# A change to a kernel

A Trainium2 kernel in Tile. Each change is traced through the code before it is run; then its result is given, and at the end why.

## The inputs

The reference program's inputs, by name, type and shape:

~~~text
x: float32 [16, 256, 28, 28]
L0_conv_centroids1: float32 [256, 16, 9]
L0_conv_wsub1: float32 [256, 9, 256]
L0_conv_bn1_gamma: float32 [256]
L0_conv_bn1_beta: float32 [256]
L0_conv_bn1_mean: float32 [256]
L0_conv_bn1_var: float32 [256]
L0_conv_centroids2: float32 [256, 16, 9]
L0_conv_wsub2: float32 [256, 9, 256]
L0_conv_bn2_gamma: float32 [256]
L0_conv_bn2_beta: float32 [256]
L0_conv_bn2_mean: float32 [256]
L0_conv_bn2_var: float32 [256]
L0_conv_se_w1: float32 [256, 16]
L0_conv_se_b1: float32 [16]
L0_conv_se_w2: float32 [16, 256]
L0_conv_se_b2: float32 [256]
~~~

## The kernel

This version passes the check below. Parts that the changes do not touch are left out, as marked.

~~~python
from contextlib import ExitStack
import concourse.bass as bass
import concourse.tile as tile
from concourse import mybir
from concourse.masks import make_block_diagonal
from concourse._compat import with_exitstack
F32 = mybir.dt.float32
I32 = mybir.dt.int32
U32 = mybir.dt.uint32
AF = mybir.ActivationFunctionType
ALU = mybir.AluOpType
AX = mybir.AxisListType
PSUM = bass.MemoryType.PSUM
DRAM = bass.MemoryType.DRAM
P = 128
H = W = 28
HW = H * W
PW = 30
NPAD = PW * PW
RT = 14
N = RT * W
PTW = RT * PW
K = 16
S = 9
NS = 9
NST = 18
# ... lines 27 to 38 stand in the diff
@with_exitstack
def kernel_body(
    ctx: ExitStack,
    tc: tile.TileContext,
    x: bass.AP,
    wd1: bass.AP,
    cwa1: bass.AP,
    cwb1: bass.AP,
    ws1: bass.AP,
    sk2: bass.AP,
    ks2: bass.AP,
    wsub2: bass.AP,
    konst: bass.AP,
    nhalf: bass.AP,
    ids: bass.AP,
    vec: bass.AP,
    se_w1: bass.AP,
    se_b1: bass.AP,
    se_w2: bass.AP,
    out: bass.AP,
):
    nc = tc.nc
    B, C, _ = x.shape
    NB = C // P
    RED = se_w1.shape[1]
    const = ctx.enter_context(tc.tile_pool(name="const", bufs=1))
    dram = ctx.enter_context(tc.tile_pool(name="dram", bufs=1, space=DRAM))
    small = ctx.enter_context(tc.tile_pool(name="small", bufs=2))
    p_acc = ctx.enter_context(tc.tile_pool(name="p_acc", bufs=1, space=PSUM))
    p_ring = ctx.enter_context(tc.tile_pool(name="p_ring", bufs=7, space=PSUM))
    gmat = const.tile([P, P], F32, name="gmat")
    make_block_diagonal(nc, gmat, 8)
    ctx.enter_context(tc.manual_schedule())
    def bank(name):
# ... lines 73 to 82 stand in the diff
    d_sk = dram.tile([C, S * K], F32, name="d_sk")
    d_ks = dram.tile([C, S * K], F32, name="d_ks")
    d_wa = dram.tile([2 * C, 4 * C], F32, name="d_wa")
    d_wb = dram.tile([C, C], F32, name="d_wb")
    d_sc = dram.tile([1, C], F32, name="d_sc")
    d_fl = dram.tile([1, 1], I32, name="d_fl")
# ... lines 89 to 96 stand in the diff
        t = io.tile([P, NB, HW], F32, tag="xt", name="xt")
        (eng or nc.sync).dma_start(t, x[b].rearrange("(b p) n -> p b n", p=P))
        xs[b] = t
    load_x(0)
    def load(ap, name, eng=None):
        t = const.tile(list(ap.shape), ap.dtype, name=name)
        (eng or nc.sync).dma_start(t, ap)
        return t
    wts = {}
    def load_wd(l, hh, eng=None):
        t = wpool.tile([P, 4, 4, 32], F32, tag=f"wd{hh}", name=f"wd{hh}")
        src = wd1 if l is None else d_wd[l]
        (eng or nc.sync).dma_start(t.rearrange("p a b c -> p (a b c)"), src[:, 512 * hh : 512 * hh + 512])
        wts["wd", hh] = t
    def load_cw(l, hh, eng=None):
        for n, src in (("cwa", cwa1 if l == 0 else d_cwa), ("cwb", cwb1 if l == 0 else d_cwb)):
            t = wpool.tile([P, 4, 4, 32], F32, tag=f"{n}{hh}", name=f"{n}{hh}")
            (eng or nc.sync).dma_start(t.rearrange("p a b c -> p (a b c)"), src[:, 512 * hh : 512 * hh + 512])
            wts[n, hh] = t
    def load_ws(l, hh, eng=None):
        t = wpool.tile([P, NS, C], F32, tag=f"ws{hh}", name=f"ws{hh}")
        eng = eng or nc.sync
        if l == 0:
            eng.dma_start(t, ws1[:, NS * hh : NS * hh + NS, :])
        else:
# ... lines 122 to 141 stand in the diff
    kbias = kst[:, 16:48]
# ... lines 143 to 167 stand in the diff
            sh = const.tile([P, NB], F32, name=f"bnsh{l}")
            rsqrt(sc, va, BN_EPS, NB)
            nc.vector.tensor_mul(sc, sc, ga)
            nc.vector.tensor_mul(sh, mu, sc)
            nc.vector.tensor_sub(sh, be, sh)
            bn.append((sc, sh))
    cst = const.tile([P, 64], F32, name="cst")
    def center(wf, n):
        for c0 in range(0, n, 384):
            w = min(384, n - c0)
            sq = rpool.tile([P, N], F32, tag="xy", name="sq")
            nc.vector.tensor_mul(sq[:, :w], wf[:, c0 : c0 + w], wf[:, c0 : c0 + w])
            ps = bank("sqp")
            nc.tensor.matmul(ps[:, :w], lhsT=nhalf_sb, rhs=sq[:, :w], start=True, stop=True)
            nc.vector.tensor_add(wf[:, c0 : c0 + w], wf[:, c0 : c0 + w], ps[:, :w])
        g = wf.rearrange("p (g k) -> p g k", k=K)
        nc.vector.tensor_reduce(cst[:, : n // K], g, axis=AX.X, op=ALU.add)
        nc.vector.tensor_scalar_mul(cst[:, : n // K], cst[:, : n // K], 1.0 / K)
        nc.vector.tensor_sub(g, g, cst[:, : n // K].unsqueeze(2).to_broadcast([P, n // K, K]))
    nrm = const.tile([P, B + 1, 3, NB], F32, name="nrm")
    gst = {}
    def gn_stats(b, k):
        if k == 0:
            gst[b] = (
                small.tile([P, NB, 2, 6], F32, name="gn_st"),
                small.tile([P, NB, 2], F32, name="gn_mv"),
            )
        st, mv = gst[b]
        for i in range(2):
            nc.vector.bn_stats(st[:, k, i, :], xs[b][:, k, i * (HW // 2) : (i + 1) * (HW // 2)])
        nc.vector.bn_aggr(mv[:, k, :], st[:, k])
    def gn_mean(b):
        st, mv = gst[b]
        ps = bank("gnp")[:, : 2 * NB]
        nc.tensor.matmul(ps, lhsT=gmat, rhs=mv.rearrange("p b t -> p (b t)"), start=True, stop=True)
        gm = small.tile([P, NB, 2], F32, name="gn_gm")
        nc.vector.tensor_copy(gm.rearrange("p b t -> p (b t)"), ps)
        dv = small.tile([P, NB], F32, name="gn_dv")
# ... lines 206 to 208 left out
    def gn_var(b):
        gm, dv = gst.pop(b)
        ps = bank("gnp")[:, :NB]
        nc.tensor.matmul(ps, lhsT=gmat, rhs=dv, start=True, stop=True)
        var = small.tile([P, NB], F32, name="gn_var")
        nc.vector.tensor_add(var, gm[:, :, 1], ps)
        nc.vector.tensor_copy(nrm[:, b, 0, :], gm[:, :, 0])
        rsqrt(nrm[:, b, 1, :], var, GN_EPS, NB)
        nc.gpsimd.tensor_tensor(nrm[:, b, 2, :], nrm[:, b, 0, :], nrm[:, b, 1, :], ALU.mult)
        nc.gpsimd.tensor_scalar(nrm[:, b, 2, :], nrm[:, b, 2, :], -1.0, None, op0=ALU.mult)
    def grid(t):
        return t.rearrange("p (r w) -> p r w", w=PW)
    def gn_apply(b, k, eng=None):
        xt = xs[b]
        (eng or nc.gpsimd).tensor_scalar(
# ... lines 224 to 240 stand in the diff
        for i in range(4):
            bk = bank("lg")
            for c in range(4):
# ... lines 244 to 266 stand in the diff
            nc.scalar.copy(raw[:, N * i : N * i + N], bk[:, :N])
        u["raw", mm] = raw
    def wide_turn(u, mm):
        z = io.tile([P, 4 * N], F32, tag="pb", name="z")
        nc.vector.transpose(z, u["raw", mm])
        mx = small.tile([P, N // 4], F32, name="mx")
        zk = z.rearrange("p (g k) -> p g k", k=K)
        nc.vector.tensor_reduce(mx, zk, axis=AX.X, op=ALU.max)
        u["z", mm] = z, mx
    def wide_sub(u, mm):
        z, mx = u["z", mm]
        zk = z.rearrange("p (g k) -> p g k", k=K)
        nc.vector.tensor_sub(zk, zk, mx.unsqueeze(2).to_broadcast([P, N // 4, K]))
    def wide_back(u, mm):
        z, _ = u.pop(("z", mm))
        nc.vector.transpose(u["raw", mm], z)
    def wide_exp(u, mm):
        raw = u.pop(("raw", mm))
        nc.scalar.activation(raw, raw, AF.Exp, scale=2.0)
        u["e", mm] = [raw[:, N * i : N * i + N] for i in range(4)]
    def num_a(u, mm):
        bs = [bank("na") for _ in range(2)]
        es = u["e", mm]
        for i in range(4):
            for r in range(2):
                nc.tensor.matmul(
                    bs[r][32 * i : 32 * i + 32, :N],
                    lhsT=wts["cwa", u["hh"]][64 * r : 64 * r + 64, mm, i, :],
                    rhs=es[i][64 * r : 64 * r + 64, :],
# ... lines 296 to 306 stand in the diff
            es = u["e", mm]
            for i in range(4):
                for r in range(2):
                    nc.tensor.matmul(
                        bs[r][32 * i : 32 * i + 32, :N],
                        lhsT=wts["cwb", u["hh"]][64 * r : 64 * r + 64, mm, i, :],
                        rhs=es[i][64 * r : 64 * r + 64, :],
                        start=(mm == 0), stop=(mm == 3),
                    )
        u["nb"] = bs
    def split_b(u):
        b0, _ = u["nb"]
        y = rpool.tile([P, N], F32, tag="xy", name="y")
        nc.scalar.activation(y, b0[:, :N], AF.Identity, bias=zero, scale=m_hi)
        xx = rpool.tile([P, N], F32, tag="xy", name="x")
        nc.scalar.activation(xx, b0[:, :N], AF.Identity, bias=zero, scale=m_lo)
        u["xy"] = xx, y
    def join_b(u):
# ... lines 325 to 331 stand in the diff
        u["r"] = r
    def recip_dve(u):
        nc.vector.reciprocal(u["r"], u["r"])
    def mask_of(k):
        if k == 8:
# ... lines 337 to 346 stand in the diff
            accs[o] = p_acc.tile([P, 512], F32, tag="acc", name="acc")
        nc.tensor.matmul(
            accs[o][:, :N], lhsT=wts["ws", u["hh"]][:, k, o * P : (o + 1) * P], rhs=u["q", k],
            start=first, stop=last,
        )
    ys = {}
    def evacuate(l, b, t, o):
        sc, sh = bn[l]
        acc = accs.pop(o)
        if l == 0:
            nc.scalar.activation(
                grid(hpads[o])[:, 1 + RT * t : 1 + RT * t + RT, 1 : W + 1],
                acc[:, :N].rearrange("p (r w) -> p r w", w=W), AF.Relu,
                bias=sh[:, o : o + 1], scale=sc[:, o : o + 1],
            )
        else:
            if (b, "sum") not in ys:
                ys[b, "sum"] = small.tile([P, NB, 2], F32, name="ysum")
            if (b, o) not in ys:
                ys[b, o] = io.tile([P, HW], F32, tag="pc", name="y", bufs=3)
            nc.scalar.activation(
                ys[b, o][:, N * t : N * t + N], acc[:, :N], AF.Identity,
                bias=sh[:, o : o + 1], scale=sc[:, o : o + 1], accum_out=ys[b, "sum"][:, o, t : t + 1],
# ... lines 370 to 385 stand in the diff
        nc.vector.tensor_reduce(csum[:, o : o + 1], c2[:, : S * K], axis=AX.X, op=ALU.max)
        nc.vector.tensor_scalar_mul(c2[:, 512 : 512 + S * K], c2[:, : S * K], -1.0)
        m2 = small.tile([P, 1], F32, name="cm2")
        nc.vector.tensor_reduce(m2, c2[:, 512 : 512 + S * K], axis=AX.X, op=ALU.max)
        nc.vector.tensor_max(csum[:, o : o + 1], csum[:, o : o + 1], m2)
        nc.vector.tensor_reduce(mean, g, axis=AX.X, op=ALU.add)
        nc.vector.tensor_scalar_mul(mean, mean, 1.0 / K)
        nc.vector.tensor_sub(d, g, mean.unsqueeze(2).to_broadcast([P, S, K]))
        nc.vector.tensor_scalar_max(c2[:, 256 : 256 + S * K], c2[:, 256 : 256 + S * K], 0.0)
        pk = small.tile([P, K], F32, name="pk")
        nc.vector.tensor_reduce(
            pk, c2[:, 256 : 256 + S * K].rearrange("p (s k) -> p k s", k=K), axis=AX.X, op=ALU.add
        )
        nc.vector.tensor_reduce(posn[:, o : o + 1], pk, axis=AX.X, op=ALU.max)
# ... lines 400 to 409 stand in the diff
        ge, gt = row[:, 256:512], row[:, 512:768]
        nc.vector.tensor_scalar(ge, row[:, :C], score[:, o : o + 1], None, op0=ALU.is_ge)
        nc.vector.tensor_scalar(gt, row[:, :C], score[:, o : o + 1], None, op0=ALU.is_gt)
        nc.vector.tensor_sub(ge, ge, gt)
        nc.vector.tensor_mul(ge, ge, before[:, o, :])
        nc.vector.tensor_add(ge, ge, gt)
        rf = small.tile([P, 1], F32, name="rf")
        nc.vector.tensor_reduce(rf, ge, axis=AX.X, op=ALU.add)
        ri = small.tile([P, 1], U32, name="ri", bufs=2)
        nc.vector.tensor_copy(ri, rf)
        idx["rank", o] = ri
    def rank_look(o):
        t = const.tile([P, MAPC], U32, name=f"idx{o}")
        nc.gpsimd.indirect_dma_start(
            out=t, out_offset=None, in_=ids,
# ... lines 425 to 430 stand in the diff
        nc.gpsimd.indirect_dma_start(
            out=dst, out_offset=bass.IndirectOffsetOnAxis(ap=c[:, 0:1], axis=0), in_=src, in_offset=None
# ... lines 433 to 455 stand in the diff
        st = pw["st"]
        f = st[:, 512:1536].rearrange("p (g a k) -> p g a k", a=2, k=K)
        for a in range(2):
            nc.vector.tensor_scalar(
                f[:, :, a, :], st[:, :512].rearrange("p (g k) -> p g k", k=K),
                m_wd[:, a : a + 1], None, op0=ALU.mult,
            )
    def prep_wd2():
        st = pw.pop("st")
# ... lines 465 to 475 stand in the diff
        pw["st"] = st
    def prep_cwa():
        st = pw["st"]
        src = st[:, : 32 * S].rearrange("p (g s) -> p g s", s=S)
# ... lines 480 to 486 stand in the diff
        f = st[:, 512:1536].rearrange("p (m i n) -> p m i n", i=4, n=32)
        for m in range(8):
# ... lines 489 to 495 stand in the diff
        ps = bank("sep")[:, :1]
        n = 0
        for k in range(NB):
            for i in range(2):
                nc.tensor.matmul(
                    ps[0:RED], lhsT=w1_sb[:, k, :], rhs=ysum[:, k, i : i + 1],
                    start=(n == 0), stop=(n == 2 * NB - 1),
                )
                n += 1
        hid = small.tile([RED, 1], F32, name="se_hid")
        nc.scalar.activation(hid, ps[0:RED], AF.Relu, bias=b1_sb, scale=1.0 / HW)
        se[b] = hid
    def se_gate(b):
        hid = se[b]
        ps = bank("sep")[:, :NB]
        for k in range(NB):
            nc.tensor.matmul(
                ps[:, k : k + 1], lhsT=w2_sb[:, k * P : (k + 1) * P], rhs=hid, start=True, stop=True
            )
        gt = small.tile([P, NB], F32, name="se_gt")
        for k in range(NB):
            nc.scalar.activation(
                gt[:, k : k + 1], ps[:, k : k + 1], AF.Exp, bias=nb2_sb[:, k : k + 1], scale=-1.0
# ... lines 519 to 522 left out
    def finish(b, k):
        gt = se[b]
        y = ys[b, k]
        xt = xs[b]
        nc.scalar.activation(y, y, AF.Identity, bias=nrm[:, b, 2, k : k + 1], scale=gt[:, k : k + 1])
        nc.vector.scalar_tensor_tensor(y, xt[:, k], nrm[:, b, 1, k : k + 1], y, op0=ALU.mult, op1=ALU.add)
        nc.vector.scalar_tensor_tensor(y, y, 0.0, xt[:, k], op0=ALU.max, op1=ALU.add)
    def store(b, k, dst=None, eng=None):
        (eng or nc.sync).dma_start(out[b, k * P : (k + 1) * P, :] if dst is None else dst, ys.pop((b, k)))
        if k == NB - 1:
            se.pop(b)
            xs.pop(b)
            ys.pop((b, "sum"))
    jobs = {}
    def at(cl, sub, f, *a, **kw):
        jobs.setdefault((cl, sub), []).append((f, a, kw))
    blocks = []
    for l in range(2):
        for b in range(B):
            for t in range(2):
# ... lines 543 to 581 stand in the diff
            g = 8 * (l * B + b)
            k = g + 5
            for t in range(2):
# ... lines 585 to 672 stand in the diff
            nc.gpsimd.dma_start(t, x[bass.ds(it, 1)].rearrange("o (b p) n -> p (o b) n", p=P))
            xs[B] = t
            xp = io.tile([P, NB, NPAD], F32, tag="pa", name="xpad")
            nc.vector.memset(xp.rearrange("p b n -> p (b n)"), 0.0)
            for k in range(NB):
                gn_stats(B, k)
            gn_mean(B)
            gn_var(B)
            for k in range(NB):
                nc.gpsimd.tensor_scalar(
# ... lines 683 to 689 stand in the diff
                    for hp in hpads:
                        nc.vector.memset(hp, 0.0)
                for hh in range(2):
                    load_wd(l, hh)
                    load_cw(l, hh)
                    load_ws(l, hh)
# ... lines 696 to 705 stand in the diff
                            wide_sub(u, mm)
                            wide_back(u, mm)
                            raw = u.pop(("raw", mm))
                            es = []
                            for i in range(4):
                                e = epool.tile([P, N], F32, tag="e", name="e")
# ... lines 712 to 725 stand in the diff
                                lookup(us[hh], s, o, hh == 0 and s == 0, hh == 1 and s == NS - 1)
                        evacuate(l, B, t2, o)
                if l == 0:
                    for o in range(NB):
                        to_home2(B, o)
            se_hidden(B)
            se_gate(B)
            for k in range(NB):
                finish(B, k)
                store(B, k, out[bass.ds(it, 1), k * P : (k + 1) * P, :].rearrange("o p n -> p (o n)"), nc.gpsimd)
_NAMES = ("L0_conv_centroids", "L0_conv_wsub")
def _lay_out(inputs):
# ... lines 738 to 740 left out
    bsz, ch = x.shape[:2]
    arrays = {"in_x": x.reshape(bsz, ch, -1)}
    cent, wsub = f(_NAMES[0] + "1"), f(_NAMES[1] + "1")
    wd = np.zeros((P, 8, 4, 32), np.float32)
    cwa = np.zeros((P, 8, 4, 32), np.float32)
    cwb = np.zeros((P, 8, 4, 32), np.float32)
    ws = np.zeros((P, NST, ch), np.float32)
    ids = np.zeros((ch, MAPC), np.uint32)
    konst = np.zeros((P, 816), np.float32)
    for c0 in range(ch):
        i, a, m, c = digits(c0)
# ... lines 752 to 758 stand in the diff
        ws[32 * i + 8 * c4 : 32 * i + 8 * c4 + 8, NS * hh + 2 * mm + r] = wsub[c0, :8]
        ws[32 * i + rn, NS * hh + 8] = wsub[c0, 8]
# ... lines 761 to 769 stand in the diff
        konst[p, 1] = p % 32 >= 16
# ... lines 771 to 778 stand in the diff
    arrays["in_cwa1"] = cwa.reshape(P, -1)
    arrays["in_cwb1"] = cwb.reshape(P, -1)
    arrays["in_ws1"] = ws
    cent, wsub = f(_NAMES[0] + "2"), f(_NAMES[1] + "2")
    arrays["in_sk2"] = cent.transpose(0, 2, 1).reshape(ch, -1)
    arrays["in_ks2"] = cent.reshape(ch, -1)
    arrays["in_wsub2"] = wsub.reshape(ch, -1)
    arrays["in_konst"] = konst
    arrays["in_nhalf"] = nhalf
    arrays["in_ids"] = ids
    names = [f"L0_conv_bn{l}_{v}" for l in "12" for v in ("gamma", "beta", "mean", "var")] + ["L0_conv_se_b2"]
    arrays["in_vec"] = np.stack([f(n).reshape(-1, P).T for n in names], axis=2)
    for n in ("se_w1", "se_b1", "se_w2"):
        arrays["in_" + n] = f("L0_conv_" + n)
    return {n: np.ascontiguousarray(a) for n, a in arrays.items()}, x.shape
def kernel(**inputs):
# ... lines 795 to 800 left out
    args = [nc.dram_tensor(n, a.shape, _mybir.dt.from_np(a.dtype), kind="ExternalInput").ap() for n, a in arrays.items()]
    flat = arrays["in_x"].shape
    args.append(nc.dram_tensor("out_0_dram", flat, _mybir.dt.float32, kind="ExternalOutput").ap())
# ... lines 804 to 807 left out
~~~

## The check

Each version is built for the chip and then run in the instruction-level simulator with its race detector on. The run must end, and the outputs must be finite and agree with the reference within bounds. A version can fail by a data race, a semaphore race, a deadlock, NaN or inf, wrong values, a read of memory that it has not written, or a refusal by the build. The simulator fills memory that was never written with NaN and refuses most reads of bytes that still belong to an earlier tile. Tile gives a tile its slot at its first write; tiles of one tag take their slots in the order in which the code first writes them, while other ready work may be reordered; a deadlock over slots is found when the kernel is built. The race detector takes semaphore waits and drains, with what follows from them, as order. Queue order serves between TensorE's matmuls and transposes, except in the row-tile case below; on another engine it does not order a compute instruction's write after an earlier compute instruction's read, whatever the distance. It also counts as data races, when nothing orders them, two engines on one PSUM bank and 32-partition quadrant, reads included; two matmuls from different row tiles of one tiling mode into one bank and quadrant; and two Pool instructions in which different Q7 cores both read or both write the same 16 partitions, the cores being counted from each operand's start partition. A wait on an engine's compute instruction covers its earlier compute instructions. Most reads of SBUF or PSUM bytes last written under another tensor's name are refused, padding included.

## Change 1, to the kernel above

~~~diff
--- before.py
+++ after.py
@@ -27,12 +27,18 @@
 GN_EPS = 1e-5
 BN_EPS = 1e-5
 SHIFT = 75.0
-LIM = (-1.0, -1.0)
+LIM = 1.0e36
 CLIM = 64.0
-MAPC = 5
-def digits(slot):
-    ia, m, c = slot >> 5, (slot >> 2) & 7, slot & 3
-    return ia >> 1, ia & 1, m, c
+MAPC = 7
+HROW = NPAD - 1
+NPT = 3
+def digits(h):
+    g, j = h & 7, h >> 3
+    return g >> 1, g & 1, j >> 2, j & 3
+def tap_row(s):
+    dy, dx = divmod(s, 3)
+    return dy + (0, 8, 3)[dx]
+BIAS_ROW = 11
 def rows_of(m, c, a):
     r, c4, mm = c >> 1, 2 * (c & 1) + a, m & 3
     return r, c4, mm, 16 * r + 4 * mm + c4, 16 * (1 - r) + 4 * mm + c4
@@ -73,10 +79,10 @@
         return p_ring.tile([P, 512], F32, tag="ps", name=name)
     def view(t, off, dims):
         return bass.AP(t.tensor, t.offset + off, [list(d) for d in dims])
-    home1 = [dram.tile([C, NPAD], F32, name=f"home1_{b}") for b in range(B)]
-    home2 = [dram.tile([C, NPAD], F32, name=f"home2_{b}") for b in range(B)]
-    home1.append(dram.tile([C, NPAD], F32, name="home1_x"))
-    home2.append(dram.tile([C, NPAD], F32, name="home2_x"))
+    home1 = [dram.tile([C, 2, HROW], F32, name=f"home1_{b}") for b in range(B)]
+    home2 = [dram.tile([C, 2, HROW], F32, name=f"home2_{b}") for b in range(B)]
+    home1.append(dram.tile([C, 2, HROW], F32, name="home1_x"))
+    home2.append(dram.tile([C, 2, HROW], F32, name="home2_x"))
     d_wd = [dram.tile([P, 1024], F32, name=f"d_wd{l}") for l in range(2)]
     d_cwa = dram.tile([P, 1024], F32, name="d_cwa")
     d_cwb = dram.tile([P, 1024], F32, name="d_cwb")
@@ -89,8 +95,8 @@
     nc.scalar.preload_act_table_set("natural_log_exp_and_others")
     io = ctx.enter_context(tc.tile_pool(name="io", bufs=1))
     wpool = ctx.enter_context(tc.tile_pool(name="wpool", bufs=1))
-    epool = ctx.enter_context(tc.tile_pool(name="epool", bufs=17))
-    qpool = ctx.enter_context(tc.tile_pool(name="qpool", bufs=31))
+    epool = ctx.enter_context(tc.tile_pool(name="epool", bufs=25))
+    qpool = ctx.enter_context(tc.tile_pool(name="qpool", bufs=25))
     rpool = ctx.enter_context(tc.tile_pool(name="rpool", bufs=2))
     xs = {}
     def load_x(b, eng=None):
@@ -122,20 +128,18 @@
             eng.dma_start(t[:, 0:8, :], view(d_wa, hh * 8 * P * C, [[C, P], [P * C, 8], [1, C]]))
             eng.dma_start(t[:, 8, :], d_wb[hh * P : hh * P + P, :])
         wts["ws", hh] = t
-    load_wd(None, 0)
     nhalf_sb = load(nhalf, "nhalf_sb")
+    for hh in range(2):
+        load_wd(None, hh)
     kst = load(konst, "kst")
-    load_wd(None, 1)
-    vecs = load(vec, "vecs")
     load_cw(0, 0)
     load_cw(0, 1)
-    load_ws(0, 0)
-    load_ws(0, 1)
+    vecs = load(vec, "vecs", nc.gpsimd)
     w1_sb = const.tile([P, NB, RED], F32, name="w1_sb")
-    nc.sync.dma_start(w1_sb, se_w1.rearrange("(b p) r -> p b r", p=P))
-    w2_sb = load(se_w2, "w2_sb")
+    nc.gpsimd.dma_start(w1_sb, se_w1.rearrange("(b p) r -> p b r", p=P))
+    w2_sb = load(se_w2, "w2_sb", nc.gpsimd)
     b1_sb = const.tile([RED, 1], F32, name="b1_sb")
-    nc.sync.dma_start(b1_sb, se_b1.rearrange("(p o) -> p o", o=1))
+    nc.gpsimd.dma_start(b1_sb, se_b1.rearrange("(p o) -> p o", o=1))
     m_lo, m_hi, zero = kst[:, 0:1], kst[:, 1:2], kst[:, 2:3]
     m_cw = kst[:, 3:7]
     m_wd = kst[:, 7:9]
@@ -143,25 +147,25 @@
     before = kst[:, 48:560].rearrange("p (b n) -> p b n", b=2)
     m_b = kst[:, 560:688].rearrange("p (m n) -> p m n", m=4)
     ones_b = kst[:, 688:816].rearrange("p (m n) -> p m n", m=4)
-    pts = [const.tile([P, 16, PTW], F32, name=f"pt{i}") for i in range(2)]
+    pts = [const.tile([P, 8, PTW], F32, name=f"pt{i}") for i in range(NPT)]
     xpad = io.tile([P, NB, NPAD], F32, tag="pa", name="xpad")
     hpads = [io.tile([P, NPAD], F32, tag="pc", name="hpad", bufs=3) for _ in range(NB)]
-    nc.vector.memset(xpad[:, 0], 0.0)
-    nc.gpsimd.memset(xpad[:, 1], 0.0)
     nc.gpsimd.tensor_scalar(gmat, gmat, 1.0 / 8.0, None, op0=ALU.mult)
     mhalf = const.tile([P, NB], F32, name="mhalf")
     nc.gpsimd.memset(mhalf, -0.5)
+    nc.vector.memset(xpad[:, 0], 0.0)
+    nc.gpsimd.memset(xpad[:, 1], 0.0)
+    nc.vector.memset(pts[0], 1.0)
+    nc.gpsimd.memset(pts[1], 1.0)
     def rsqrt(dst, src, eps, n):
         t = small.tile([P, n], F32, name="rs_t")
         nc.gpsimd.tensor_scalar(t, src, eps, None, op0=ALU.add)
         nc.gpsimd.tensor_tensor(dst, t, mhalf[:, :n], ALU.pow)
     nb2_sb = const.tile([P, NB], F32, name="nb2_sb")
-    wmax = [const.tile([P, 8], F32, name=f"wmax{l}") for l in range(2)]
+    wsum = const.tile([P, 8 * B], F32, name="wsum")
     bn = []
     def setup_bn():
         nc.vector.tensor_scalar_mul(nb2_sb, vecs[:, :, 8], -1.0)
-        for t in wmax:
-            nc.vector.memset(t, 0.0)
         for l in range(2):
             ga, be, mu, va = (vecs[:, :, 4 * l + i] for i in range(4))
             sc = const.tile([P, NB], F32, name=f"bnsc{l}")
@@ -224,17 +228,25 @@
             grid(xpad[:, k])[:, 1 : H + 1, 1 : W + 1], xt[:, k].rearrange("p (r w) -> p r w", w=W),
             nrm[:, b, 0, k : k + 1], nrm[:, b, 1, k : k + 1], op0=ALU.subtract, op1=ALU.mult,
         )
-    def to_home1(b, eng=None):
-        xs.pop(b)
-        (eng or nc.gpsimd).dma_start(home1[b].rearrange("(b p) n -> p b n", p=P), xpad)
-    def patches(u, eng=None):
+    def twice(t):
+        return view(t, 0, [t.ap[0], [1, 2], [1, HROW]])
+    def to_home1(b, k, eng=None):
+        if k == NB - 1:
+            xs.pop(b)
+        (eng or nc.gpsimd).dma_start(home1[b][k * P : (k + 1) * P], twice(xpad[:, k]))
+    def patches(u, p, eng=None):
         hm = (home1 if u["l"] == 0 else home2)[u["b"]]
-        for s in range(S):
-            dy, dx = divmod(s, 3)
-            (eng or nc.sync).dma_start(
-                u["pt"][s::16, :, : PTW - 2],
-                view(hm, 16 * u["hh"] * NPAD + (RT * u["t"] + dy) * PW + dx,
-                     [[32 * NPAD, 8], [NPAD, 16], [1, PTW - 2]]),
+        at0 = ((u["hh"] * P + 8 * 8 * p) * 2) * HROW + RT * u["t"] * PW
+        pt = u["pt", p]
+        eng = eng or nc.sync
+        for dy in range(3):
+            eng.dma_start(
+                pt[dy::8, :, : PTW - 2],
+                view(hm, at0 + dy * PW, [[HROW, 16], [16 * HROW, 8], [1, PTW - 2]]),
+            )
+            eng.dma_start(
+                pt[3 + dy :: 16, :, : PTW - 2],
+                view(hm, at0 + dy * PW + 2, [[2 * HROW, 8], [16 * HROW, 8], [1, PTW - 2]]),
             )
     def logits(u, mm):
         bs = []
@@ -244,23 +256,18 @@
                 nc.tensor.matmul(
                     bk[32 * c : 32 * c + 32, :N].rearrange("p (r w) -> p r w", w=W),
                     lhsT=wts["wd", u["hh"]][32 * i : 32 * i + 32, mm, c, :],
-                    rhs=u["pt"][32 * i : 32 * i + 32, 4 * mm + c, :].rearrange("p (r w) -> p r w", w=PW)[:, :, :W],
+                    rhs=u["pt", mm // 2][32 * i : 32 * i + 32, 4 * (mm % 2) + c, :].rearrange("p (r w) -> p r w", w=PW)[:, :, :W],
                     start=True, stop=True,
                 )
             bs.append(bk)
         u["lg", mm] = bs
     def exps(u, mm):
         es = []
-        wt = small.tile([P, 4], F32, name="wt", bufs=4)
-        for i, bk in enumerate(u.pop(("lg", mm))):
+        for bk in u.pop(("lg", mm)):
             e = epool.tile([P, N], F32, tag="e", name="e")
-            nc.scalar.activation(e, bk[:, :N], AF.Exp, scale=2.0, accum_out=wt[:, i : i + 1])
+            nc.scalar.activation(e, bk[:, :N], AF.Exp, scale=2.0)
             es.append(e)
         u["e", mm] = es
-        u["wt", mm] = wt
-    def watch(u, mm):
-        wm = wmax[u["l"]][:, 4 * (mm % 2) : 4 * (mm % 2) + 4]
-        nc.gpsimd.tensor_tensor(wm, wm, u.pop(("wt", mm)), ALU.add)
     def wide_copy(u, mm):
         raw = io.tile([P, 4 * N], F32, tag="pa", name="raw")
         for i, bk in enumerate(u.pop(("lg", mm))):
@@ -296,11 +303,6 @@
                     start=True, stop=True,
                 )
         u["na", mm] = bs
-    def copy_a(u, mm):
-        for r, bk in enumerate(u.pop(("na", mm))):
-            q = qpool.tile([P, N], F32, tag="q", name="q")
-            nc.scalar.copy(q, bk[:, :N])
-            u["q", 2 * mm + r] = q
     def num_b(u):
         bs = [bank("nb") for _ in range(2)]
         for mm in range(4):
@@ -325,7 +327,10 @@
         _, b1 = u.pop("nb")
         xx, y = u.pop("xy")
         r = rpool.tile([P, N], F32, tag="r", name="r")
-        nc.vector.scalar_tensor_tensor(r, b1[:, :N], m_lo, y, op0=ALU.mult, op1=ALU.add)
+        w = u["w"]
+        nc.vector.scalar_tensor_tensor(
+            r, b1[:, :N], m_lo, y, op0=ALU.mult, op1=ALU.add, accum_out=wsum[:, w : w + 1]
+        )
         q = qpool.tile([P, N], F32, tag="q", name="q")
         nc.vector.scalar_tensor_tensor(q, b1[:, :N], m_hi, xx, op0=ALU.mult, op1=ALU.add)
         u["q", 8] = q
@@ -337,10 +342,18 @@
             return [(xx + 16) % 32 for xx in range(32)]
         mm, r = divmod(k, 2)
         return [16 * (1 - r) + 4 * mm + (xx >> 3) for xx in range(32)]
-    def scale_q(u, k):
-        rb = rpool.tile([P, N], F32, tag="rb", name="rb")
+    def spread(u, k):
+        rb = rpool.tile([P, N], F32, tag="rb", name="rb", bufs=5)
         nc.vector.stream_shuffle(rb, u["r"], mask_of(k))
-        nc.vector.tensor_mul(u["q", k], u["q", k], rb)
+        u["rb", k] = rb
+    def scale_b(u):
+        nc.vector.tensor_mul(u["q", 8], u["q", 8], u.pop(("rb", 8)))
+    def scale_a(u, mm):
+        for r, bk in enumerate(u.pop(("na", mm))):
+            k = 2 * mm + r
+            q = qpool.tile([P, N], F32, tag="q", name="q")
+            nc.vector.tensor_mul(q, bk[:, :N], u.pop(("rb", k)))
+            u["q", k] = q
     accs = {}
     def lookup(u, k, o, first, last):
         if first:
@@ -370,16 +383,21 @@
             )
     idx = {}
     def to_home2(b, o):
-        nc.gpsimd.indirect_dma_start(
-            out=home2[b], out_offset=bass.IndirectOffsetOnAxis(ap=idx[o][:, 0:1], axis=0),
-            in_=hpads[o], in_offset=None,
-        )
+        for r in range(2):
+            nc.gpsimd.indirect_dma_start(
+                out=home2[b].rearrange("c u n -> (c u) n"),
+                out_offset=bass.IndirectOffsetOnAxis(ap=idx["home", o, r][:, 0:1], axis=0),
+                in_=hpads[o][:, r : r + HROW], in_offset=None,
+            )
     score = const.tile([P, NB], F32, name="score")
     posn = const.tile([P, NB], F32, name="posn")
     csum = const.tile([P, NB], F32, name="csum")
-    def code_spread(o):
+    def code_load(o):
         c2 = io.tile([P, 1568], F32, tag="pb", name="c2")
         nc.gpsimd.dma_start(c2[:, : S * K], sk2[o * P : (o + 1) * P, :])
+        idx["c2"] = c2
+    def code_spread(o):
+        c2 = idx.pop("c2")
         mean = small.tile([P, S], F32, name="cmean")
         g = c2[:, : S * K].rearrange("p (s k) -> p s k", k=K)
         d = c2[:, 256 : 256 + S * K].rearrange("p (s k) -> p s k", k=K)
@@ -400,10 +418,10 @@
     def rank_score(o):
         nc.vector.tensor_reduce(score[:, o : o + 1], hpads[o], axis=AX.X, op=ALU.max)
         nc.vector.tensor_mul(score[:, o : o + 1], score[:, o : o + 1], posn[:, o : o + 1])
-        nc.sync.dma_start(view(d_sc, o * P, [[1, P], [1, 1]]), score[:, o : o + 1])
+        nc.gpsimd.dma_start(view(d_sc, o * P, [[1, P], [1, 1]]), score[:, o : o + 1])
     def rank_row():
         row = io.tile([P, 1568], F32, tag="pb", name="row")
-        nc.sync.dma_start(row[:, :C], view(d_sc, 0, [[0, P], [1, C]]))
+        nc.gpsimd.dma_start(row[:, :C], view(d_sc, 0, [[0, P], [1, C]]))
         idx["row"] = row
     def rank_make(o):
         row = idx["row"]
@@ -425,6 +443,10 @@
             in_offset=bass.IndirectOffsetOnAxis(ap=idx["rank", o][:, 0:1], axis=0),
         )
         idx[o] = t
+        for r in range(2):
+            c = const.tile([P, 1], U32, name=f"hidx{o}{r}")
+            nc.gpsimd.tensor_copy(c, t[:, 5 + r : 6 + r])
+            idx["home", o, r] = c
     def scatter(dst, col, o, src):
         c = small.tile([P, 1], U32, name="sidx", bufs=4)
         nc.gpsimd.tensor_copy(c, idx[o][:, col : col + 1])
@@ -433,23 +455,23 @@
         )
     def prep_codes(o):
         st = io.tile([P, 1568], F32, tag="pb", name="st")
-        nc.sync.dma_start(st[:, : S * K], sk2[o * P : (o + 1) * P, :])
-        nc.sync.dma_start(st[:, 256 : 256 + S * K], ks2[o * P : (o + 1) * P, :])
+        nc.gpsimd.dma_start(st[:, : S * K], sk2[o * P : (o + 1) * P, :])
+        nc.gpsimd.dma_start(st[:, 256 : 256 + S * K], ks2[o * P : (o + 1) * P, :])
         scatter(d_sk, 0, o, st[:, : S * K])
         scatter(d_ks, 1, o, st[:, 256 : 256 + S * K])
     def prep_sub(o, part):
         st = io.tile([P, 1568], F32, tag="pb", name="st")
         n = 4 * C if part < 2 else C
-        nc.sync.dma_start(st[:, :n], wsub2[o * P : (o + 1) * P, part * 4 * C : part * 4 * C + n])
+        nc.gpsimd.dma_start(st[:, :n], wsub2[o * P : (o + 1) * P, part * 4 * C : part * 4 * C + n])
         scatter(d_wa if part < 2 else d_wb, 2 + part, o, st[:, :n])
     pw = {}
     def prep_wd0():
         st = io.tile([P, 1568], F32, tag="pb", name="st")
         nc.gpsimd.memset(st[:, :512], 0.0)
         for s in range(S):
-            nc.sync.dma_start(
-                st[s::16, :512].rearrange("p (a k) -> p a k", k=K),
-                view(d_sk, s * K, [[32 * S * K, 8], [S * K, 32], [1, K]]),
+            nc.gpsimd.dma_start(
+                st[tap_row(s) :: 16, :512].rearrange("p (a k) -> p a k", k=K),
+                view(d_sk, s * K, [[S * K, 8], [8 * S * K, 32], [1, K]]),
             )
         pw["st"] = st
     def prep_wd1():
@@ -465,11 +487,11 @@
         center(st[:, 512:1536], 1024)
         f = st[:, 512:1536].rearrange("p (g n) -> p g n", n=32)
         nc.vector.tensor_sub(f, f, kbias.unsqueeze(1).to_broadcast([P, 32, 32]))
-        nc.sync.dma_start(d_wd[1], st[:, 512:1536])
+        nc.gpsimd.dma_start(d_wd[1], st[:, 512:1536])
     def prep_cw0():
         st = io.tile([P, 1568], F32, tag="pb", name="st")
         for g in range(8):
-            nc.sync.dma_start(
+            nc.gpsimd.dma_start(
                 st[16 * g : 16 * g + 16, : 32 * S].rearrange("p (g s) -> p g s", s=S),
                 view(d_ks, g * 32 * S * K, [[S, K], [S * K, 32], [1, S]]),
             )
@@ -480,7 +502,7 @@
         f = st[:, 512:1536].rearrange("p (g n) -> p g n", n=32)
         for c in range(4):
             nc.vector.tensor_scalar(f[:, :, 8 * c : 8 * c + 8], src[:, :, 0:8], m_cw[:, c : c + 1], None, op0=ALU.mult)
-        nc.sync.dma_start(d_cwa, st[:, 512:1536])
+        nc.gpsimd.dma_start(d_cwa, st[:, 512:1536])
     def prep_cwb():
         st = pw.pop("st")
         src = st[:, : 32 * S].rearrange("p (m i s) -> p m i s", i=4, s=S)
@@ -489,7 +511,7 @@
             nc.vector.tensor_copy(f[:, m], m_b[:, m % 4, :].unsqueeze(1).to_broadcast([P, 4, 32]))
             nc.vector.tensor_mul(f[:, m], f[:, m], src[:, m, :, 8:9].to_broadcast([P, 4, 32]))
             nc.vector.tensor_add(f[:, m], f[:, m], ones_b[:, m % 4, :].unsqueeze(1).to_broadcast([P, 4, 32]))
-        nc.sync.dma_start(d_cwb, st[:, 512:1536])
+        nc.gpsimd.dma_start(d_cwb, st[:, 512:1536])
     se = {}
     def se_hidden(b):
         ysum = ys[b, "sum"]
@@ -543,39 +565,35 @@
                 for hh in range(2):
                     blocks.append({"l": l, "b": b, "t": t, "hh": hh})
     for j, u in enumerate(blocks):
-        u["pt"] = pts[j % 2]
+        g = 2 * j
+        u["w"] = j
         wide = u["l"] == 1 and u["hh"] == 0
-        g = 2 * j
-        at(g - 3, 2.5, patches, u)
         for p in range(2):
+            u["pt", p] = pts[(g + p) % NPT]
+            at(g + p - NPT, 0.5, patches, u, p)
             for q in range(2):
                 mm = 2 * p + q
-                at(g + p, 1.0 + 0.1 * q, logits, u, mm)
+                at(g + p, 0.1 + 0.1 * q, logits, u, mm)
                 if wide and mm == 0:
-                    at(g, 1.02, wide_copy, u, mm)
-                    at(g, 1.03, wide_turn, u, mm)
-                    at(g, 1.04, wide_sub, u, mm)
-                    at(g, 1.05, wide_back, u, mm)
-                    at(g + 1, 0.5, wide_exp, u, mm)
+                    at(g, 0.12, wide_copy, u, mm)
+                    at(g, 1.9, wide_turn, u, mm)
+                    at(g + 1, 0.8, wide_sub, u, mm)
+                    at(g + 1, 0.81, wide_back, u, mm)
+                    at(g + 1, 1.95, wide_exp, u, mm)
                 else:
-                    at(g + p, 1.02 + 0.1 * q, exps, u, mm)
-                    at(g + p, 1.5, watch, u, mm)
-        early, late = ((1, 3), (0, 2)) if wide else ((0, 1), (2, 3))
-        if wide:
-            early, late = (1,), (2, 3, 0)
-        for mm in early:
-            at(g + 1, 0.3, num_a, u, mm)
-            at(g + 1, 0.4, copy_a, u, mm)
-        at(g + 2, 0.1, num_b, u)
-        at(g + 2, 0.15, split_b, u)
-        at(g + 2, 0.2, join_b, u)
-        for mm in late:
-            at(g + 2, 0.3, num_a, u, mm)
-            at(g + 2, 0.4, copy_a, u, mm)
-        at(g + 2, 0.25, recip_dve, u)
-        order = [2 * mm + r for mm in early + late for r in range(2)] + [8]
-        for n, k in enumerate(order):
-            at(g + 2 + (n >= 4), 1.6 if n < 4 else 0.6, scale_q, u, k)
+                    at(g + p, 0.12 + 0.1 * q, exps, u, mm)
+        at(g + 2, 1.3, num_b, u)
+        at(g + 2, 1.4, split_b, u)
+        at(g + 2, 1.5, join_b, u)
+        at(g + 2, 1.6, recip_dve, u)
+        at(g + 2, 1.7, spread, u, 8)
+        at(g + 2, 1.71, scale_b, u)
+        for mm in range(4):
+            c = g + 3 + mm // 2
+            for r in range(2):
+                at(c - 1, 1.8, spread, u, 2 * mm + r)
+            at(c, 1.0, num_a, u, mm)
+            at(c, 1.1, scale_a, u, mm)
     byk = {(u["l"], u["b"], u["t"], u["hh"]): u for u in blocks}
     for l in range(2):
         for b in range(B):
@@ -585,88 +603,90 @@
                 for o in range(2):
                     for hh in range(2):
                         u = byk[l, b, t, hh]
-                        for s in range(NS):
-                            at(k, 2.0, lookup, u, s, o, hh == 0 and s == 0, hh == 1 and s == NS - 1)
+                        for s in (8, 0, 1, 2, 3, 4, 5, 6, 7):
+                            at(k, 2.0, lookup, u, s, o, hh == 0 and s == 8, hh == 1 and s == 7)
                         k += 1
                     at(k, 0.0, evacuate, l, b, t, o)
             if l == 0:
                 if b == 0:
                     for o in range(2):
-                        at(1 + o, 1.9, code_spread, o)
-                        at(g + (11, 13)[o], 0.01, rank_score, o)
-                        at(g + 13, 0.03, rank_make, o)
-                        at(g + 13, 0.04, rank_look, o)
-                        at(g + 13, 0.05, to_home2, b, o)
-                    at(g + 13, 0.02, rank_row)
+                        at(5 + 2 * o, 2.1, code_load, o)
+                        at(6 + 2 * o, 1.9, code_spread, o)
+                        at(g + (11, 13)[o], 0.3, rank_score, o)
+                        at(g + 13, 2.2, rank_make, o)
+                        at(g + 13, 2.3, rank_look, o)
+                        at(g + 13, 2.4, to_home2, b, o)
+                    at(g + 13, 0.4, rank_row)
                 else:
-                    at(g + 11, 0.05, to_home2, b, 0)
-                    at(g + 13, 0.05, to_home2, b, 1)
+                    at(g + 11, 0.3, to_home2, b, 0)
+                    at(g + 13, 0.3, to_home2, b, 1)
                 if b + 1 < B:
-                    at(g, 2.6, load_x, b + 1)
-                    at(g + 1, 1.7, gn_stats, b + 1, 0)
-                    at(g + 2, 1.7, gn_stats, b + 1, 1)
-                    at(g + 2, 2.1, gn_mean, b + 1)
-                    at(g + 3, 2.1, gn_var, b + 1)
+                    at(g - 1 if b else 1, 2.6, load_x, b + 1)
                     for q in range(NB):
-                        at(g + 4, 0.7, gn_apply, b + 1, q)
-                    at(g + 4, 0.8, to_home1, b + 1)
+                        at(g + 1 + 2 * q if b else 3, 1.95, gn_stats, b + 1, q)
+                    at(g + 4, 1.05, gn_mean, b + 1)
+                    at(g + 4, 1.35, gn_var, b + 1)
+                    for q in range(NB):
+                        at(g + 4, 2.0 + 0.1 * q, gn_apply, b + 1, q)
+                        at(g + 4, 2.01 + 0.1 * q, to_home1, b + 1, q)
             else:
                 at(g + 9, 2.6, load_x, b)
                 at(g + 13, 2.1, se_hidden, b)
                 at(g + 14, 2.1, se_gate, b)
                 for q in range(NB):
-                    at(g + 15, 0.05 + 0.6 * q, finish, b, q)
-                    at(g + 15, 0.06 + 0.6 * q, store, b, q)
+                    at(g + 15, 1.9 + 0.01 * q, finish, b, q)
+                    at(g + 15, 1.9 + 0.01 * q, store, b, q)
+    at(2, 0.6, load_ws, 0, 0)
+    at(3, 0.6, load_ws, 0, 1)
     for o in range(2):
         at(18 + o, 2.7, prep_codes, o)
         for part in range(3):
             at(20 + 3 * o + part, 2.7, prep_sub, o, part)
     at(28, 2.7, prep_wd0)
     at(31, 1.9, prep_wd1)
-    at(32, 2.1, prep_wd2)
+    at(32, 1.05, prep_wd2)
     at(34, 2.7, prep_cw0)
     at(37, 1.9, prep_cwa)
     at(39, 1.9, prep_cwb)
     g = 8 * B
-    at(g - 2, 1.9, load_wd, 1, 0)
-    at(g, 1.9, load_wd, 1, 1)
-    at(g - 1, 1.9, load_cw, 1, 0)
-    at(g + 1, 1.9, load_cw, 1, 1)
+    at(g - 2, 0.4, load_wd, 1, 0)
+    at(g, 0.4, load_wd, 1, 1)
+    at(g, 2.2, load_cw, 1, 0)
+    at(g + 2, 2.2, load_cw, 1, 1)
     at(g + 3, 2.2, load_ws, 1, 0)
     at(g + 4, 2.2, load_ws, 1, 1)
     for k in range(NB):
         gn_stats(0, k)
     gn_mean(0)
+    gn_var(0)
+    for k in range(NB):
+        gn_apply(0, k, nc.vector)
+        to_home1(0, k, nc.sync)
+    nc.gpsimd.memset(pts[2], 1.0)
     for hh in range(2):
         center(wts["wd", hh].rearrange("p a b c -> p (a b c)"), 512)
-    gn_var(0)
-    gn_apply(0, 0, nc.vector)
-    gn_apply(0, 1)
-    to_home1(0, nc.sync)
-    nc.gpsimd.memset(pts[0], 1.0)
-    nc.vector.memset(pts[1], 1.0)
-    for hh in range(2):
         nc.gpsimd.dma_start(d_wd[0][:, 512 * hh : 512 * hh + 512], wts["wd", hh].rearrange("p a b c -> p (a b c)"))
     setup_bn()
     for t in hpads:
-        nc.vector.memset(t, 0.0)
+        nc.gpsimd.memset(t, 0.0)
     for key in sorted(jobs):
         for f, a, kw in jobs[key]:
             f(*a, **kw)
     fl = const.tile([P, 4], F32, name="fl")
-    for l in range(2):
-        nc.vector.tensor_reduce(fl[:, l : l + 1], wmax[l], axis=AX.X, op=ALU.max)
-        nc.vector.tensor_scalar(fl[:, l : l + 1], fl[:, l : l + 1], LIM[l], None, op0=ALU.is_gt)
+    ok = small.tile([P, 2, 8 * B], F32, name="ok", bufs=1)
+    nc.vector.tensor_scalar(ok[:, 0], wsum, LIM, None, op0=ALU.is_le)
+    nc.vector.tensor_scalar(ok[:, 1], wsum, 0.0, None, op0=ALU.is_ge)
+    nc.vector.tensor_reduce(fl[:, 0:1], ok.rearrange("p a n -> p (a n)"), axis=AX.X, op=ALU.min)
+    nc.vector.tensor_scalar(fl[:, 0:1], fl[:, 0:1], -1.0, 1.0, op0=ALU.mult, op1=ALU.add)
     nc.vector.tensor_reduce(fl[:, 2:3], csum, axis=AX.X, op=ALU.max)
     nc.vector.tensor_scalar(fl[:, 2:3], fl[:, 2:3], CLIM, None, op0=ALU.is_gt)
-    nc.vector.tensor_add(fl[:, 0:1], fl[:, 0:1], fl[:, 1:2])
     nc.vector.tensor_add(fl[:, 0:1], fl[:, 0:1], fl[:, 2:3])
     nc.vector.memset(fl[:, 3:4], 1.0)
     ps = bank("flp")[:, :1]
     nc.tensor.matmul(ps[0:1], lhsT=fl[:, 3:4], rhs=fl[:, 0:1], start=True, stop=True)
     fi = const.tile([1, 1], I32, name="fi")
     nc.vector.tensor_copy(fi, ps[0:1])
-    rv = nc.values_load(fi[0:1, 0:1], min_val=0, max_val=3 * P, skip_runtime_bounds_check_because="a sum of flags")
+    rv = nc.values_load(fi[0:1, 0:1], min_val=0, max_val=2 * P, skip_runtime_bounds_check_because="a sum of flags")
     with tc.If(rv > 0):
         with tc.For_i(0, B, 1) as it:
             t = io.tile([P, NB, HW], F32, tag="xt", name="xt")
@@ -683,7 +703,8 @@
                     grid(xp[:, k])[:, 1 : H + 1, 1 : W + 1], t[:, k].rearrange("p (r w) -> p r w", w=W),
                     nrm[:, B, 0, k : k + 1], nrm[:, B, 1, k : k + 1], op0=ALU.subtract, op1=ALU.mult,
                 )
-            nc.gpsimd.dma_start(home1[B].rearrange("(b p) n -> p b n", p=P), xp)
+            for k in range(NB):
+                nc.gpsimd.dma_start(home1[B][k * P : (k + 1) * P], twice(xp[:, k]))
             for l in range(2):
                 if l == 0:
                     hpads[:] = [io.tile([P, NPAD], F32, tag="pc", name="hpad", bufs=3) for _ in range(NB)]
@@ -696,10 +717,12 @@
                 for t2 in range(2):
                     us = []
                     for hh in range(2):
-                        u = {"l": l, "b": B, "t": t2, "hh": hh, "pt": pts[hh]}
+                        u = {"l": l, "b": B, "t": t2, "hh": hh, "w": 0}
                         us.append(u)
-                        patches(u)
                         for mm in range(4):
+                            if mm % 2 == 0:
+                                u["pt", mm // 2] = pts[mm // 2]
+                                patches(u, mm // 2)
                             logits(u, mm)
                             wide_copy(u, mm)
                             wide_turn(u, mm)
@@ -712,14 +735,17 @@
                                 nc.scalar.activation(e, raw[:, N * i : N * i + N], AF.Exp, scale=2.0)
                                 es.append(e)
                             u["e", mm] = es
-                            num_a(u, mm)
-                            copy_a(u, mm)
                         num_b(u)
                         split_b(u)
                         join_b(u)
                         recip_dve(u)
-                        for k in range(NS):
-                            scale_q(u, k)
+                        spread(u, 8)
+                        scale_b(u)
+                        for mm in range(4):
+                            for r in range(2):
+                                spread(u, 2 * mm + r)
+                            num_a(u, mm)
+                            scale_a(u, mm)
                     for o in range(2):
                         for hh in range(2):
                             for s in range(NS):
@@ -752,7 +778,8 @@
         r, c4, mm, rn, rs = rows_of(m, c, a)
         hh = m >> 2
         ka = slice(32 * c + 16 * a, 32 * c + 16 * a + 16)
-        wd[32 * i + 16 * a : 32 * i + 16 * a + 9, m, c, 16 * a : 16 * a + 16] = cent[c0].T
+        for s in range(S):
+            wd[32 * i + 16 * a + tap_row(s), m, c, 16 * a : 16 * a + 16] = cent[c0][:, s]
         cwa[ka, m, i, 8 * c4 : 8 * c4 + 8] = cent[c0][:, :8]
         cwb[ka, m, i, rn] = cent[c0][:, 8]
         cwb[ka, m, i, rs] = 1.0
@@ -761,9 +788,8 @@
         konst[ka, 3 + c4] = 1.0
         konst[ka, 560 + 32 * mm + rn] = 1.0
         konst[ka, 688 + 32 * mm + rs] = 1.0
-        n = 32 * m + 4 * (2 * i + a) + c
         wa = (2 * m + r) * 16 + 4 * i + c4
-        ids[n] = (c0, (2 * c + a) * 32 + 4 * m + i, 2 * wa, 2 * wa + 1, hh * P + 32 * i + rn)
+        ids[c0] = (c0, (2 * c + a) * 32 + 4 * m + i, 2 * wa, 2 * wa + 1, hh * P + 32 * i + rn, 2 * c0, 2 * c0 + 1)
     nhalf = np.zeros((P, P), np.float32)
     for p in range(P):
         konst[p, 0] = p % 32 < 16
@@ -771,8 +797,8 @@
         konst[p, 7 + (p // 16) % 2] = 1.0
         for b in range(2):
             konst[p, 48 + 256 * b : 48 + 256 * b + b * P + p] = 1.0
-        nhalf[p, p - p % 16 + 9] = -0.5
-        if p % 16 == 9:
+        nhalf[p, p - p % 16 + BIAS_ROW] = -0.5
+        if p % 16 == BIAS_ROW:
             a = (p // 16) % 2
             konst[p, 16 + 16 * a : 32 + 16 * a] = SHIFT / 2
     arrays["in_wd1"] = wd.reshape(P, -1)
~~~

### Trace

1. Diff by hunk.
 - Constants: `LIM`, `MAPC = 7`, `HROW = 899`, `NPT = 3`, new `digits`, `tap_row`, `BIAS_ROW = 11`.
 - `home1`/`home2` become `[C, 2, HROW]` in DRAM.
 - `epool` goes from 17 to 25 slots, `qpool` from 31 to 25.
 - Constant loads are reordered and some move to `nc.gpsimd`. `load_ws` becomes two jobs.
 - `pts`: three tiles `[P, 8, PTW]` instead of two of `[P, 16, PTW]`. `wmax` is replaced by `wsum`.
 - `to_home1`, `patches` and `logits` use a patch tile per half block. `exps` loses its accumulator, and `watch` and `copy_a` go.
 - `join_b` gains `accum_out`. `scale_q` becomes `spread` (tag "rb", 5 slots), `scale_b` and `scale_a`, the last reading PSUM.
 - `to_home2` scatters twice through new index tiles. Rank and prep DMAs move to gpsimd.
 - The job times are rewritten. The prologue, flag computation, fallback loop and host layout follow.

2. Patch addresses. `pt[dy::8, :, : PTW - 2]` names partitions 8q+dy for q = 0..15, with source step `HROW`. So q selects channel q//2 and copy q%2, which gives taps dx=0 at row dy and dx=1 at row 8+dy. `pt[3 + dy :: 16]` gives dx=2 at row 3+dy. `tap_row` returns dy, dy+8, dy+3, the same rows. For the channel, `digits` gives h = 8(4m+c)+g. The source base is 128hh+64p with step 8 channels, and `logits` reads index `4 * (mm % 2) + c`. For h=77: g=5, j=9, m=2, c=1, so p=1 and index 1, and 64+8+5=77. It closes.

3. Does the dx=2 read leave its row? At t=1, dy=2 the last index is 420+60+2+417 = 899, and a row holds 0..898. Element 899 is therefore element 0 of copy 1, which is pad element 1 of the same channel. The pad row is zero, and the wanted corner element 899 is also zero. The address is inside the tensor and is written by `twice(xpad[:, k])`, or by the r=1 scatter. It closes with the right value.

4. Unpatched rows. Rows 6, 7 and 11..15 keep 1.0 from the memsets, `pts[2]` included, which is set before the jobs. Row 11 carries the bias and matches `nhalf` and `kbias`. Columns 418 and 419 lie outside `[:, :, :W]`. It closes.

5. Reuse of `pts`. Half block n uses `pts[n % 3]`, and its patches run at (n-3, 0.5). The earlier user's logits are at (n-3, 0.1) and (n-3, 0.2), so they precede it. `to_home1(b+1)` at (g+4, 2.01) and (g+4, 2.11) precedes the patches at (g+5, 0.5). It closes.

6. Slots of tag "q". Block G writes q8 at (G+2, 1.5), four tiles at (G+3, 1.1) and four at (G+4, 1.1). With g=8b, the lookups of block g end at g+7. Just before (g+7, 2.0) the live tiles are 9 of block g, 9 of g+2 and 5 of g+4, which is 23. The same count holds at g+11. Against 25 slots it closes, and blocks are released in their order of allocation.

7. Tag "rb". `spread` for k=8 is consumed at 1.71. Four more come at (G+2, 1.8) and are read at (G+3, 1.1), then four at (G+3, 1.8) are read at (G+4, 1.1). At most 5 are needed, which closes. Tag "acc": each `evacuate` at (k, 0.0) precedes the next first lookup at (k, 2.0), which closes.

8. Tag "e", 25 slots. The writer is `e = epool.tile(...)` with `nc.scalar.activation(e, bk[:, :N], AF.Exp, scale=2.0)`, four tiles per mm, at `at(g + p, 0.12 + 0.1 * q, exps, u, mm)`. The readers are `num_b` at (G+2, 1.3), then `num_a` at `c = g + 3 + mm // 2`, sub 1.0. A tile is released only after its last reader.
 - cl 0: block 0, mm 0 and 1: 8 tiles live.
 - cl 1: block 0, mm 2 and 3: 16 live.
 - cl 2: block 1 (G=2), mm 0 and 1: 24 live. `num_b` of block 0 runs at (2, 1.3), yet its `num_a` calls come only at (3, 1.0) and (4, 1.0), so nothing is released.
 - cl 3: block 1, mm 2 and 3 at 0.12 and 0.22 want 8 more, 32 in all. The 25th fits. The 26th must wait for a tile of block 0, mm 0, and therefore for `num_a` at (3, 1.0).
 The former timing had at most 16 live against 17 slots, since `num_a` of a block ended at (g+2, 0.3) before the next block's exps at (g+2, 1.02).

9. Could `num_a` simply run early and free the slot? It writes `bank("na")` from `p_ring`, tag "ps", 7 slots, and tiles of one tag are first written in code order. At cl 3 that order is four "lg" banks for mm 2, four for mm 3, then the "na" banks. The "nb" banks of block 0 were freed by `split_b` at (2, 1.4) and `join_b` at (2, 1.5), so all 7 slots can be available. The logits take 7. The one exp with an e slot releases one bank, and the eighth "lg" bank takes it. All 7 slots are then held by banks waiting for exps:
 - the next exp needs an e slot, held by block 0;
 - that slot needs `num_a` of block 0, mm 0;
 - `num_a` needs a ring bank;
 - a ring bank needs an exp.
 The `acc` bank belongs to another pool and gives no relief. The cycle closes under strict code order, where TensorE's later logits already sit in front of `num_a`. It also closes if ready work is reordered, because the tag order fixes the banks.

10. Correction check on step 8: could the wide path lower the count? `wide` needs `u["l"] == 1`, so blocks 0 and 1 use plain `exps` for every mm. Could block 0's e tiles be released earlier by another definition of `num_a`? Its printed lines read `es[i][64 * r : 64 * r + 64, :]` directly from `u["e", mm]`. The count stands.

11. A build refusal ahead of this? Per partition, `epool` grows by 8×1568 = 12544 bytes and "rb" by 3×1568 = 4704. `qpool` shrinks by 6×1568 = 9408 and `pts` by 53760-40320 = 13440. The main buffers fall by 5600 bytes, so space closes. In `scale_a`, `tensor_mul(q, bk[:, :N], rb)` has one PSUM input on VectorE, which respects the limit of one PSUM tensor input stated in the Trainium skill, "PSUM — Partial Sum Buffer". `join_b` keeps one PSUM input, and its accumulator goes to fp32 SBUF. The gpsimd index copies touch only SBUF.

12. Remaining places. `load_wd(1, 0)` at (8B-2, 0.4) follows the last layer-0 use at 8B-3. `load_cw(1, 1)` at (8B+2, 2.2) follows `num_a` at (8B+2, 1.0). `load_ws` at cl 2 and 3 precedes the first lookup at (5, 2.0). `code_load` at 5 and 7 is paired with `code_spread` at 6 and 8. In the fallback each iteration holds 16 e tiles per block and reads them before the second block's last exps need slots: 16+9 reaches 25 only after block 0's `num_a` calls. These close.

13. Weighing. The certain fault is the cycle at cl 3: 32 e tiles wanted from 25 slots, while the only releasing matmuls stand behind eight "lg" banks in a ring of seven. It does not depend on data or timing, and slot deadlocks are found when the kernel is built, before any simulated value matters. No other fault was found that comes earlier. The forecast is a deadlock.

Verdict before the run: it deadlocks (chance of passing: 6 in 100).

### Result

The version deadlocked.

~~~text
DeadlockException: Deadlock detected!
Tile e_544 (needed by I-545, InstActivation from kernel.py::268) is waiting for a slot of tag 'e' (without tag= or offset=, a tile's tag is its name) of pool 'epool' (bufs=25); all of that tag's slots are held by e_298, e_300, e_302, e_304, e_326, e_328, e_330, e_332, e_360, e_362, e_364, e_366, e_388, e_390, e_392, e_394, e_424, e_426, e_428, e_430, e_452, e_454, e_456, e_458, e_542.
Tile na_586 (needed by I-588, InstMatmult from kernel.py::299) is waiting for a slot of tag 'ps' of pool 'p_ring' (bufs=7); all of that tag's slots are held by lg_527, lg_532, lg_537, lg_550, lg_555, lg_560, lg_565.
If the tiles on a line above must be live at the same time, raise bufs= for their tag or give some of them another tag.
  line 830, in kernel: with _tile.TileContext(nc) as tc:
~~~

## Trying a fix

Steps 8 and 9 found this: `e_298` to `e_458` are the 24 tiles held at cl 2, `e_542` is the 25th and `e_544` the 26th. `na_586` waits behind the seven `lg` banks, `lg_527` to `lg_565`. The repair must put `num_a` and its `scale_a` before that cl's logits.

~~~diff
--- before.py
+++ after.py
@@ -593,6 +593,6 @@
             for r in range(2):
                 at(c - 1, 1.8, spread, u, 2 * mm + r)
-            at(c, 1.0, num_a, u, mm)
-            at(c, 1.1, scale_a, u, mm)
+            at(c, 0.05, num_a, u, mm)
+            at(c, 0.06, scale_a, u, mm)
     byk = {(u["l"], u["b"], u["t"], u["hh"]): u for u in blocks}
     for l in range(2):
~~~

At each cl, two `num_a` calls release eight e tiles before eight are written, so plain blocks peak at 24 of 25. They hold four ring banks, and `scale_a` frees these before the logits. Its `rb` tiles come from 1.8 of the cl before. The q peak stays 23, and both `load_cw` jobs still follow the last layer-0 `num_a`. No buffer grows. What remains is a value or race fault elsewhere in the large change that the build stop hid. Chance of passing: 83 in 100.

The patched version passed the check.

The run confirms that moving `num_a` and `scale_a` to 0.05 and 0.06 cures the deadlock, though not on a chip. All buffers and the half-block split stay. The logits of a `cl` no longer come before these `num_a` calls. "must put" is too strong: the message also offers a larger `bufs`, which was not tried. That both `load_cw` jobs follow the last layer-0 `num_a` holds only for each job's own `hh`: `load_cw(1, 0)` at (8B, 2.2) comes before the last ones of `hh` 1. "At each cl" is false, since `num_a` starts at cl 3. The other hunks were not proven one by one.

## Why change 1 failed

The rule that decides is the check's: tiles of one tag are first written in code order, and a deadlock over slots is found when the kernel is built. The `na` bank stands after all eight `lg` banks in that order. Before the change, a block's last `num_a` ran at (g+2, 0.3), ahead of the next block's exps at (g+2, 1.02), so 17 slots of tag "e" held the 16 live tiles.

On a chip. The build stops while the instructions are being ordered, so no program exists and nothing reaches a chip.

The trace in hindsight. The forecast of a deadlock was right, and steps 8 and 9 decided it. Step 1 is wrong to list `to_home1` among the users of a patch tile: it only copies `xpad` to `home1`. Recounts agree with 23 live q tiles in step 6, at most 5 rb tiles in step 7, element 899 in step 3 and a net fall of 5600 bytes in step 11. The failing build bears out the answer of step 9, that `num_a` could not run early. That build did not test the patch contents of steps 2 to 4. The patched version ran and passed with them unchanged, and no second fault showed.

To carry over. When a schedule moves the last reader of a tag to later, or its writers to earlier, count the tag's live tiles at each step up to that reader. Where the count exceeds `bufs`, check whether the releasing instruction itself waits for the blocked writers, for example through a slot of another tag that they keep full.
